# A change to a kernel

A Trainium2 kernel in raw Bass. Each change is traced through the code before it is run; then its result is given, and at the end why.

## The inputs

The reference program's inputs, by name, type and shape:

~~~text
x: float32 [8, 1024, 128]
adj: float32 [8, 1024, 1024]
L0_gnn_w_se: float32 [3, 128]
L0_gnn_b_se: float32 [3]
L0_gnn_conv1_w: float32 [128, 128, 1]
L0_gnn_bn1_g: float32 [128]
L0_gnn_bn1_b: float32 [128]
L0_gnn_bn1_m: float32 [128]
L0_gnn_bn1_v: float32 [128]
L0_gnn_conv2_w: float32 [128, 128, 17]
L0_gnn_bn2_g: float32 [128]
L0_gnn_bn2_b: float32 [128]
L0_gnn_bn2_m: float32 [128]
L0_gnn_bn2_v: float32 [128]
L0_gnn_w_msg: float32 [128, 128]
L0_gnn_b_msg: float32 [128]
L0_gnn_w_ih: float32 [384, 256]
L0_gnn_b_ih: float32 [384]
L0_gnn_w_hh: float32 [384, 128]
L0_gnn_b_hh: float32 [384]
~~~

## The kernel

This version passes the check below. Parts that the changes do not touch are left out, as marked.

~~~python
from contextlib import ExitStack
import concourse.bass as bass
from concourse import mybir
F32 = mybir.dt.float32
F32R = mybir.dt.float32r
ALU = mybir.AluOpType
ACT = mybir.ActivationFunctionType
AX = mybir.AxisListType
P = 128
TAPS = 17
PAD = TAPS // 2
GROUPS = -(-TAPS // 3)
FULL = TAPS // 3
EPS = 1e-5
KROWS = 16
ROFF = 32
SOFF = 4
BANK = 512
W_C1 = 0
W_MSG = W_C1 + P
W_SE = W_MSG + P
W_HH = W_SE + SOFF
W_IHC = W_HH + 3 * P
W_IHN = W_IHC + 3 * P
W_C2 = W_IHN + 3 * P
W_RAW = W_C2 + TAPS * P
W_U = [W_C2 + k * GROUPS * P for k in range(4)]
W_ALL = W_U[3] + FULL * P
(G1, B1, M1, V1, G2, B2, M2, V2, BI_R, BI_Z, BI_N, BH_R, BH_Z, BH_N) = range(14)
(SC1, SH1, SC2, SH2, HB_R, HB_Z, HB_N) = range(7)
def build(nc, xT, adjT, w_c1, w_msg, w_se, w_hh, w_ih, w_c2, vec, b_msg, b_se, out):
    B, D, N = xT.shape
    NC = N // P
    HALVES = N // BANK
    SLOTS = 4
    LPB = NC // SLOTS
    T = N // 2
    DW = (N + 2 * PAD - 2) // 2
    with ExitStack() as ctx:
        def sb(name, shape, dt=F32):
            return ctx.enter_context(nc.sbuf_tensor(name, shape, dt))
        def pb(name, shape):
            return ctx.enter_context(nc.psum_tensor(name, shape, F32))
        def sem(name):
            return ctx.enter_context(nc.semaphore(name))
        w_hi = sb("w_hi", [P, W_ALL], F32R)
        w_lo = sb("w_lo", [P, W_ALL], F32R)
        vecs = sb("vecs", [P, 14])
# ... lines 49 to 51 left out
        ident = sb("ident", [P, P])
# ... lines 53 to 73 left out
        n_hi = sb("n_hi", [P, N], F32R)
        n_lo = sb("n_lo", [P, N], F32R)
# ... lines 76 to 81 left out
        gates = sb("gates", [P, N + max(2 * N, W_RAW)])
        w_f = gates[:, N:N + W_RAW]
        g_r = gates[:, 0:N]
        g_z = gates[:, N:2 * N]
        g_n = gates[:, 2 * N:3 * N]
# ... lines 87 to 89 left out
        u2 = x_gate[:, 0:GROUPS * P]
        stats = sb("stats", [P, NC, 6])
# ... lines 92 to 94 left out
        rstd = sb("rstd", [P, NC])
        shift = sb("shift", [P, NC])
        ps_s = pb("ps_s", [P, N])
        ps_n = pb("ps_n", [P, N])
        ps_c = pb("ps_c", [P, N])
        ps_m = pb("ps_m", [P, N])
        CPB = BANK // (P + SOFF)
        def by_node_out(c, a, z):
            ps, c = (ps_m, c) if c < 2 * CPB else (ps_s, c - 2 * CPB)
            at = c // CPB * BANK + c % CPB * (P + SOFF)
            return ps[:, at + a:at + z]
        def by_node_in_m(a, z):
            banks = ps_m[:].rearrange("p (h n) -> p h n", h=2)[:, :, 0:CPB * (P + SOFF)]
# ... lines 108 to 110 left out
            return rest.rearrange("p (c n) -> p c n", n=P + SOFF)[:, :, a:z]
        w_first_in = sem("w_first_in"); w_conv_in = sem("w_conv_in"); w_gates_in = sem("w_gates_in"); v_in = sem("v_in"); x_in = sem("x_in"); xg_in = sem("xg_in")
        adj_in = [sem(f"adj_in{q}") for q in range(SLOTS)]
        y_out_free = sem("y_out_free")
        ident_zero = sem("ident_zero"); ident_set = sem("ident_set")
        w_hi_set = sem("w_hi_set"); w_lo_set = sem("w_lo_set"); w_step = sem("w_step"); se_zero = sem("se_zero")
        consts_set = sem("consts_set"); bn_eps = sem("bn_eps"); bn_rstd = sem("bn_rstd")
        dv_step = sem("dv_step"); dv_set = sem("dv_set"); pads_set = sem("pads_set")
        scores_ready = sem("scores_ready"); nmp_done = sem("nmp_done"); m1_ready = sem("m1_ready"); m2_ready = sem("m2_ready")
        m0_ready = sem("m0_ready"); m3_ready = sem("m3_ready")
        r_ready = sem("r_ready"); z_ready = sem("z_ready"); hn_ready = sem("hn_ready")
        in_ready = sem("in_ready"); conv1_ready = sem("conv1_ready"); by_node_ready = sem("by_node_ready")
        aug_ready = sem("aug_ready"); yT_ready = sem("yT_ready")
# ... lines 124 to 128 left out
        n_act = sem("n_act")
# ... lines 130 to 133 left out
        rn_set = sem("rn_set"); pre_n_set = sem("pre_n_set")
        p_set = sem("p_set"); q_set = sem("q_set"); y_set = sem("y_set"); stats_set = sem("stats_set")
# ... lines 136 to 140 left out
        def runs(eng, batch):
            batch(0, 0, True, False)
            with eng.Fori(0, (B - 2) // 2) as i:
                batch(i * 2 + 1, 1, False, False)
                batch(i * 2 + 2, 0, False, False)
            batch(B - 1, (B - 1) % 2, False, True)
        @block.sync
        def _(sp):
            def load_x(b, p):
                sp.dma_start(x_f[p][:], xT[b]).then_inc(x_in, 16)
# ... lines 151 to 196 left out
        def _(pe):
            def three(outs, w0, w1, rhs_hi, rhs_lo, first, last):
                w_h, w_l = w_hi[:, w0:w1], w_lo[:, w0:w1]
                for lhs, rhs, k in ((w_h, rhs_hi, 0), (w_h, rhs_lo, 1), (w_l, rhs_hi, 2)):
                    for o, r in zip(outs, rhs):
                        mm = pe.matmul(o, lhs, r, start=(first and k == 0), stop=(last and k == 2))
                return mm
            def banks(t, off=0):
                return [t[:, off + h * BANK:off + (h + 1) * BANK] for h in range(HALVES)]
            def scores(b, c):
                if c == 0:
                    pe.wait_ge(operands_set, 2 * (b + 1))
                else:
                    pe.wait_ge(exp_done, b * NC + c)
                for o, r in zip(banks(ps_s), banks(score_r)):
                    mm = pe.matmul(o, score_l[:, c * P:(c + 1) * P], r, start=True, stop=True)
                mm.then_inc(scores_ready, 1)
            def sum_messages(b, p, c, first):
                if c == 0:
                    pe.wait_ge(msg_lo_set, b + 1)
                    if not first:
                        pe.wait_ge(n_lo_set, b)
                pe.wait_ge(a_lo_set, b * NC + c + 1)
                m_h, m_l = (t[p][:, c * P:(c + 1) * P] for t in (msg_hi, msg_lo))
                a_h, a_l = banks(a_hi[c % 2]), banks(a_lo[c % 2])
                for lhs, rhs, k in ((m_h, a_h, 0), (m_h, a_l, 1), (m_l, a_h, 2)):
                    for o, r in zip(banks(ps_n), rhs):
                        mm = pe.matmul(o, lhs, r, start=(c == 0 and k == 0), stop=(c == NC - 1 and k == 2))
                mm.then_inc(nmp_done, 1)
            M2, M1, M3, M0 = (2, 2, 0, GROUPS), (1, 1, 0, GROUPS), (3, 0, 1, FULL), (0, 0, 0, GROUPS)
            conv_passes = [(m, d, at + 3 * g, g, s, g == 0 and s == 0, g == n - 1 and s == 2)
                           for m, d, at, n in (M2, M1, M3, M0) for g in range(n) for s in range(3)]
            conv_until = (12, 13, 15, 22, 36, 42, 56, len(conv_passes))
            bank_of = {1: 0, 2: 1, 0: 0, 3: 1}
            weights_of = {2: 2, 1: 3, 3: 4, 0: 5}
            def conv2(b, n0, n1, first):
                for n in range(n0, n1):
                    m, d, i, g, s, begins, ends = conv_passes[n]
                    if begins:
                        if first:
                            pe.wait_ge(w_lo_set, weights_of[m])
                        if m != 0:
                            pe.wait_ge(d_lo_set[d], b + 1)
                        if m == 2 and not first:
                            pe.wait_ge(c_sum_set[1], b)
                        if m == 1 and not first:
                            pe.wait_ge(c_sum_set[0], b)
                        if m == 3:
                            pe.wait_ge(m2_set, b + 1)
                        if m == 0:
                            pe.wait_ge(ab_set, b + 1)
                    w = (w_lo if s == 2 else w_hi)[:, W_U[m] + g * P:W_U[m] + (g + 1) * P]
                    h = (d_lo if s == 1 else d_hi)[d][:, i % 2, i // 2:i // 2 + T]
                    mm = pe.matmul(ps_c[:, bank_of[m] * T:(bank_of[m] + 1) * T], w, h, start=begins, stop=ends)
                    if ends:
                        mm.then_inc((m0_ready, m1_ready, m2_ready, m3_ready)[m], 1)
            def conv1(n, p, ps):
                pe.wait_ge(x_lo_set, n + 1)
                three(banks(ps), W_C1, W_C1 + P, banks(x_hi[p]), banks(x_lo[p]),
                      True, True).then_inc(conv1_ready, 1)
            def by_node(n, p, left_s):
                for c in range(NC):
# ... lines 259 to 265 left out
            def score_operands(n):
                pe.wait_ge(aug_set, n + 1)
                for c in range(NC):
                    mm = pe.transpose(ps_s[:, c * P:(c + 1) * P], s_aug[:, c, :], ident[:])
                mm.then_inc(aug_ready, 1)
            def gate_hn(g, p):
                for h in range(2):
                    pe.wait_ge(normed[h], g + 1)
                three(banks(ps_m), W_HH + 2 * P, W_HH + 3 * P, banks(x_hi[p]), banks(x_lo[p]),
                      True, True).then_inc(hn_ready, 1)
            def gate_rz(g, p, j, ready):
# ... lines 277 to 285 left out
                three(banks(ps_m), W_IHC + j * P, W_IHC + (j + 1) * P, banks(c_hi), banks(c_lo),
                      False, True).then_inc(ready, 1)
            def gate_r(g, p):
                pe.wait_ge(hn_act, g + 1)
                gate_rz(g, p, 0, r_ready)
            def gate_z(g, p):
                pe.wait_ge(r_act, g + 1)
                gate_rz(g, p, 1, z_ready)
            def gate_in(g):
                pe.wait_ge(z_act, g + 1)
                three(banks(ps_m), W_IHC + 2 * P, W_IHC + 3 * P, banks(c_hi), banks(c_lo), True, False)
                three(banks(ps_m), W_IHN + 2 * P, W_IHN + 3 * P, banks(n_hi), banks(n_lo),
                      False, True).then_inc(in_ready, 1)
            def turn_y(g):
                pe.wait_ge(y_set, g + 1)
                for c in range(NC):
                    mm = pe.transpose(ps_m[:, c * P:(c + 1) * P], g_n[:, c * P:(c + 1) * P], ident[:])
                mm.then_inc(yT_ready, 1)
            def batch(b, p, first, last):
                for c in range(NC):
                    n0, n1 = conv_until[c - 1] if c else 0, conv_until[c]
                    mid = (n0 + n1) // 2
                    if c == 6 and not last:
                        pe.wait_ge(ps_s_left, b + 2)
                    scores(b, c)
                    if c in (1, 2, 3, 5):
                        mid = n0 if c == 5 else n1
                    conv2(b, n0, mid, first)
                    if not first:
                        if c == 0:
                            sum_messages(b - 1, 1 - p, NC - 1, False)
                            gate_hn(b - 1, 1 - p)
                        if c == 1:
                            gate_r(b - 1, 1 - p)
                        if c == 2:
# ... lines 321 to 323 left out
                    if c == 4 and not last:
                        if not first:
                            pe.wait_ge(pre_n_set, b)
                        conv1(b + 1, 1 - p, ps_m)
                    if c == 5 and not last:
# ... lines 329 to 335 left out
                        pe.wait_ge(exp_done, (b + 1) * NC)
                        score_operands(b + 1)
                    conv2(b, mid, n1, first)
                    if c > 0:
                        sum_messages(b, p, c - 1, first)
                if first:
                    pe.wait_ge(w_lo_set, 6)
            pe.wait_ge(ident_set, 1)
            pe.wait_ge(w_lo_set, 1)
            pe.wait_ge(x_lo_set, 1)
            by_node(0, 0, None)
            conv1(0, 0, ps_c)
            pe.wait_ge(ps_s_left, 1)
            score_operands(0)
            pe.wait_ge(h_f_set, 1)
            pe.wait_ge(msg_f_set, 1)
            runs(pe, batch)
            g, p = B - 1, (B - 1) % 2
            x_h, x_l = banks(x_hi[p]), banks(x_lo[p])
            c_h, c_l = banks(c_hi), banks(c_lo)
            pe.wait_ge(exp_done, B * NC)
            three(banks(ps_s), W_HH, W_HH + P, x_h, x_l, True, False)
            gate_hn(g, p)
            sum_messages(g, p, NC - 1, False)
            pe.wait_ge(c_sum_set[0], B)
            pe.wait_ge(c_sum_set[1], B)
            three(banks(ps_c), W_HH + P, W_HH + 2 * P, x_h, x_l, True, False)
            pe.wait_ge(c_lo_set[0], B)
            pe.wait_ge(c_lo_set[1], B)
            three(banks(ps_s), W_IHC, W_IHC + P, c_h, c_l, False, False)
            three(banks(ps_c), W_IHC + P, W_IHC + 2 * P, c_h, c_l, False, False)
            pe.wait_ge(hn_act, B)
            three(banks(ps_m), W_IHC + 2 * P, W_IHC + 3 * P, c_h, c_l, True, False)
            pe.wait_ge(n_lo_set, B)
            for ps, j, ready in ((ps_s, 0, r_ready), (ps_m, 2, in_ready), (ps_c, 1, z_ready)):
                three(banks(ps), W_IHN + j * P, W_IHN + (j + 1) * P, banks(n_hi), banks(n_lo),
                      False, True).then_inc(ready, 1)
            pe.wait_ge(pre_n_set, B)
            turn_y(g)
        @block.scalar
        def _(act):
            def exps(b, c, first):
                if not (first and c < 2):
                    act.wait_ge(a_lo_set, b * NC + c - 1)
                act.wait_ge(scores_ready, b * NC + c + 1)
                act.activation(a_f[c % 2][:], ps_s[:], ACT.Exp, scale=-1.0).then_inc(exp_done, 1)
            def a_high(b, c, first):
                if not (first and c < 2):
                    act.wait_ge(nmp_done, b * NC + c - 1)
                act.wait_ge(masked, b * NC + c + 1)
                act.copy(a_hi[c % 2][:], a_f[c % 2][:]).then_inc(a_hi_set, 1)
            def x_high(n, p, reused):
                act.wait_ge(x_in, 16 * (n + 1))
                if reused:
                    act.wait_ge(z_ready, n - 1)
                act.copy(x_hi[p][:], x_f[p][:]).then_inc(x_hi_set, 1)
            def h_full(n, prev, ps):
                act.wait_ge(conv1_ready, n + 1)
                if prev:
                    act.wait_ge(d_lo_set[0], n)
                act.activation(h_f[:, PAD:PAD + N], ps[:], ACT.Relu, bias=dv[:, SH1:SH1 + 1],
                               scale=dv[:, SC1:SC1 + 1]).then_inc(h_f_set, 1)
            def d_high(n, d, prev):
                act.wait_ge(d_f_set[d], n + 1)
                if prev:
                    act.wait_ge((m0_ready, m1_ready, m2_ready)[d], n)
                act.copy(d_hi[d][:], d_f[:]).then_inc(d_hi_set[d], 1)
# ... lines 403 to 406 left out
            def msg_high(n, p, reused):
                act.wait_ge(msg_f_set, n + 1)
                if reused:
                    act.wait_ge(nmp_done, (n - 1) * NC)
                act.activation(msg_hi[p][:], msg_f, ACT.Relu).then_inc(msg_hi_set, 1)
            def both_operands(n):
                act.wait_ge(aug_ready, n + 1)
                act.copy(score_l[:], ps_s[0:KROWS, :]).then_inc(operands_set, 1)
                act.copy(score_r[:], ps_s[ROFF:ROFF + KROWS, :]).then_inc(operands_set, 1)
            def c_high(n, odd, prev):
                act.wait_ge(c_sum_set[odd], n + 1)
                if not odd:
                    act.wait_ge(c_lo_set[1], n + 1)
                elif prev:
                    act.wait_ge(c_lo_set[0], n)
                    act.wait_ge(in_ready, n)
                act.activation(c_f[:], ab[:, odd, :], ACT.Relu, bias=dv[:, SH2:SH2 + 1]).then_inc(c_f_set, 1)
                act.activation(c_hi[:, odd::2], ab[:, odd, :], ACT.Relu,
                               bias=dv[:, SH2:SH2 + 1]).then_inc(c_hi_set, 1)
            def n_high(n, prev):
                act.wait_ge(nmp_done, (n + 1) * NC)
                if prev:
                    act.wait_ge(in_ready, n)
                act.copy(n_hi[:], ps_n[:]).then_inc(n_hi_set, 1)
            def act_hn(g):
                act.wait_ge(hn_ready, g + 1)
                act.activation(g_n, ps_m[:], ACT.Identity, bias=dv[:, HB_N:HB_N + 1],
                               scale=0.5).then_inc(hn_act, 1)
            def act_r(g, ps):
                act.wait_ge(r_ready, g + 1)
                act.activation(g_r, ps[:], ACT.Tanh, bias=dv[:, HB_R:HB_R + 1],
                               scale=0.5).then_inc(r_act, 1)
            def act_z(g, ps):
                act.wait_ge(z_ready, g + 1)
                act.wait_ge(y_out_free, 16 + 32 * g)
                act.activation(g_z, ps[:], ACT.Tanh, bias=dv[:, HB_Z:HB_Z + 1],
                               scale=0.5).then_inc(z_act, 1)
            def act_n(g):
                act.wait_ge(pre_n_set, g + 1)
                act.activation(g_r, g_r, ACT.Tanh, bias=vecs[:, BI_N:BI_N + 1]).then_inc(n_act, 1)
            def norm_apply(g):
                act.wait_ge(shift_set, g + 1)
                for c in range(NC // 2, NC):
                    ins = act.activation(y_out[:, c, :], ps_m[:, c * P:(c + 1) * P], ACT.Identity,
                                         bias=shift[:, c:c + 1], scale=rstd[:, c:c + 1])
                ins.then_inc(normed[1], 1)
            def batch(b, p, first, last):
                for c in range(NC):
# ... lines 455 to 461 left out
                        msg_high(b + 1, 1 - p, not first)
                    if c == 7 and not last:
                        both_operands(b + 1)
                    a_high(b, c, first)
                    if c == 0 and not first:
                        c_high(b - 1, 0, True)
                    if c == 1:
                        d_high(b, 1, not first)
                        if not first:
                            act_r(b - 1, ps_m)
                    if c == 2:
                        if not first:
                            act_z(b - 1, ps_m)
                        if not last:
                            x_high(b + 1, 1 - p, not first)
                    if c == 3:
                        d_high(b, 0, not first)
                        copy_m2(b)
                    if c == 4 and not last:
                        h_full(b + 1, True, ps_m)
                    if c == 5 and not last:
                        d_high(b + 1, 2, True)
                    if c == 7:
                        if not first:
                            norm_apply(b - 1)
                        c_high(b, 1, not first)
            x_high(0, 0, False)
            msg_high(0, 0, False)
            act.wait_ge(dv_set, 1)
            h_full(0, False, ps_c)
            both_operands(0)
            d_high(0, 2, False)
            runs(act, batch)
            c_high(B - 1, 0, True)
            act_hn(B - 1)
            n_high(B - 1, True)
            act_r(B - 1, ps_s)
            act_z(B - 1, ps_c)
            act_n(B - 1)
            norm_apply(B - 1)
        @block.vector
        def _(dve):
            def mask(b, c):
                dve.wait_ge(exp_done, b * NC + c + 1)
                dve.wait_ge(adj_in[c % SLOTS], 16 * (b * LPB + c // SLOTS + 1))
                dve.tensor_tensor(a_f[c % 2][:], a_f[c % 2][:], adj_ring[:, c % SLOTS, :],
                                  ALU.mult).then_inc(masked, 1)
            def a_low(b, c):
                dve.wait_ge(a_hi_set, b * NC + c + 1)
                dve.tensor_tensor(a_lo[c % 2][:], a_f[c % 2][:], a_hi[c % 2][:].bitcast(F32),
                                  ALU.subtract).then_inc(a_lo_set, 1)
            def messages_and_s(n, prev, gates_before):
                if prev:
                    dve.wait_ge(aug_set, n)
                if gates_before:
                    dve.wait_ge(q_set, n - 1)
                dve.wait_ge(by_node_ready, n + 1)
                m = 2 * CPB
                msg = msg_f.rearrange("p (c d) -> p c d", c=NC)
                dve.tensor_tensor(msg[:, m:, :], by_node_in_s(0, P),
                                  bmsg[:].unsqueeze(1).to_broadcast([P, NC - m, P]), ALU.add)
                dve.tensor_tensor(s_f[:, m:, :], by_node_in_s(P, P + SOFF),
                                  bse[:].unsqueeze(1).to_broadcast([P, NC - m, SOFF]),
                                  ALU.add).then_inc(ps_s_left, 1)
                dve.tensor_tensor(s_f[:, 0:m, :].rearrange("p (h c) k -> p h c k", h=2),
                                  by_node_in_m(P, P + SOFF),
                                  bse[:].unsqueeze(1).unsqueeze(1).to_broadcast([P, 2, CPB, SOFF]),
                                  ALU.add).then_inc(s_f_set, 1)
                dve.tensor_tensor(msg[:, 0:m, :].rearrange("p (h c) d -> p h c d", h=2), by_node_in_m(0, P),
                                  bmsg[:].unsqueeze(1).unsqueeze(1).to_broadcast([P, 2, CPB, P]),
                                  ALU.add).then_inc(msg_f_set, 1)
            def msg_low(n, p):
                dve.wait_ge(msg_hi_set, n + 1)
                dve.scalar_tensor_tensor(out=msg_lo[p][:], in0=msg_f, scalar=0.0,
                                         in1=msg_hi[p][:].bitcast(F32), op0=ALU.max,
                                         op1=ALU.subtract).then_inc(msg_lo_set, 1)
            STEPS = 10
            def score_rows(n):
                def rows(a, z, right=False):
                    o = ROFF if right else 0
                    return s_aug[:, :, o + a:o + z]
                def done(ins, k):
                    ins.then_inc(s_step, 1)
                    return n * STEPS + k
                dve.wait_ge(s_f_set, n + 1)
                done(dve.tensor_tensor(s_sq[:], s_f[:], s_f[:], ALU.mult), 1)
                at_hi = done(dve.tensor_copy(rows(0, 3).bitcast(F32R), s_f[:, :, 0:3]), 2)
                dve.wait_ge(s_step, at_hi)
                at_norm = done(dve.tensor_reduce(s_norm[:], s_sq[:, :, 0:3], AX.X, ALU.add), 3)
                at_lo = done(dve.tensor_tensor(rows(3, 6).bitcast(F32R), s_f[:, :, 0:3], rows(0, 3),
                                               ALU.subtract), 4)
                dve.wait_ge(s_step, at_norm)
                at_qhi = done(dve.tensor_copy(rows(12, 13).bitcast(F32R), s_norm[:]), 5)
                dve.wait_ge(s_step, at_lo)
                done(dve.tensor_copy(rows(6, 12), rows(0, 6)), 6)
                dve.wait_ge(s_step, at_qhi)
                at_qlo = done(dve.tensor_tensor(rows(13, 14).bitcast(F32R), s_norm[:], rows(12, 13),
                                                ALU.subtract), 7)
                done(dve.tensor_scalar(rows(0, 6, True), rows(0, 6), -2.0, None, ALU.mult), 8)
                done(dve.tensor_scalar(rows(6, 9, True), rows(3, 6), -2.0, None, ALU.mult), 9)
                done(dve.tensor_scalar(rows(9, 12, True), rows(0, 3), -2.0, None, ALU.mult), 10)
                dve.wait_ge(s_step, at_qlo)
                dve.tensor_copy(rows(14, 16, True), rows(12, 14)).then_inc(aug_set, 1)
            def add_m1(n):
                dve.wait_ge(m1_ready, n + 1)
                dve.wait_ge(x_m2_set, n + 1)
                dve.scalar_tensor_tensor(out=ab[:], in0=ps_c[:, 0:T].unsqueeze(1).to_broadcast([P, 2, T]),
                                         scalar=dv[:, SC2:SC2 + 1], in1=ab[:],
                                         op0=ALU.mult, op1=ALU.add).then_inc(ab_set, 1)
            def add_m0_or_m3(n, odd):
                dve.wait_ge((m0_ready, m3_ready)[odd], n + 1)
                dve.wait_ge(ab_set, n + 1)
                dve.scalar_tensor_tensor(out=ab[:, odd, :], in0=ps_c[:, odd * T:(odd + 1) * T],
                                         scalar=dv[:, SC2:SC2 + 1], in1=ab[:, odd, :],
                                         op0=ALU.mult, op1=ALU.add).then_inc(c_sum_set[odd], 1)
            def c_even_low(n):
                dve.wait_ge(c_hi_set, 2 * (n + 1))
                dve.tensor_tensor(c_lo[:, 0::2], c_f[:], c_hi[:, 0::2].bitcast(F32),
                                  ALU.subtract).then_inc(c_lo_set[0], 1)
            def n_low(n):
                dve.wait_ge(n_hi_set, n + 1)
                dve.tensor_tensor(n_lo[:], ps_n[:], n_hi[:].bitcast(F32), ALU.subtract).then_inc(n_lo_set, 1)
            def reset_n(g):
                dve.wait_ge(r_act, g + 1)
                dve.scalar_tensor_tensor(out=g_n, in0=g_r, scalar=1.0, in1=g_n, op0=ALU.add,
                                         op1=ALU.mult).then_inc(rn_set, 1)
            def pre_n(g):
                dve.wait_ge(in_ready, g + 1)
                dve.wait_ge(rn_set, g + 1)
                dve.tensor_tensor(g_r, ps_m[:], g_n, ALU.add).then_inc(pre_n_set, 1)
            def blend_x(g):
                dve.wait_ge(z_act, g + 1)
                dve.wait_ge(pre_n_set, g + 1)
                dve.wait_ge(xg_in, 16 * (g + 1))
                dve.scalar_tensor_tensor(out=g_n, in0=g_z, scalar=3.0, in1=x_gate[:], op0=ALU.add,
                                         op1=ALU.mult).then_inc(p_set, 1)
            def blend_n(g):
                dve.wait_ge(n_act, g + 1)
                dve.wait_ge(p_set, g + 1)
                dve.scalar_tensor_tensor(out=g_z, in0=g_z, scalar=-1.0, in1=g_r, op0=ALU.add,
                                         op1=ALU.mult).then_inc(q_set, 1)
            NORM_STEPS = 6
            def norm_stats(g):
                dve.wait_ge(yT_ready, g + 1)
                for c in range(NC):
                    ins = dve.bn_stats(stats[:, c, :], ps_m[:, c * P:(c + 1) * P])
                ins.then_inc(stats_set, 1)
                me, qe, mo, qo = (stats[:, :, k] for k in (1, 2, 4, 5))
                half = P // 2
                dve.wait_ge(stats_set, g + 1)
                dve.tensor_tensor(norm_d[:], me, mo, ALU.subtract).then_inc(norm_step, 1)
                dve.tensor_tensor(norm_m[:], me, mo, ALU.add).then_inc(norm_step, 1)
                dve.tensor_tensor(norm_q[:], qe, qo, ALU.add).then_inc(norm_step, 1)
                dve.wait_ge(norm_step, NORM_STEPS * g + 2)
                dve.tensor_tensor(norm_d[:], norm_d[:], norm_d[:], ALU.mult).then_inc(norm_step, 1)
                dve.tensor_scalar(norm_m[:], norm_m[:], -0.5, None, ALU.mult).then_inc(norm_step, 1)
                dve.wait_ge(norm_step, NORM_STEPS * g + 4)
                dve.scalar_tensor_tensor(out=norm_q[:], in0=norm_d[:], scalar=half / 2, in1=norm_q[:],
                                         op0=ALU.mult, op1=ALU.add).then_inc(norm_step, 1)
                dve.wait_ge(norm_step, NORM_STEPS * g + 6)
                dve.tensor_scalar(rstd[:], norm_q[:], 1.0 / P, 4 * EPS, ALU.mult, ALU.add).then_inc(var_set, 1)
            def norm_apply(g):
                dve.wait_ge(shift_set, g + 1)
                for c in range(NC // 2):
                    ins = dve.tensor_scalar(y_out[:, c, :], ps_m[:, c * P:(c + 1) * P],
                                            rstd[:, c:c + 1], shift[:, c:c + 1], ALU.mult, ALU.add)
                ins.then_inc(normed[0], 1)
            def batch(b, p, first, last):
                for c in range(NC):
                    mask(b, c)
                    if c == 0 and not first:
                        add_m0_or_m3(b - 1, 0)
                        n_low(b - 1)
                    if c == 2 and not first:
                        reset_n(b - 1)
                    if c == 6 and not last:
                        msg_low(b + 1, 1 - p)
                    if c == 7:
                        add_m0_or_m3(b, 1)
                    a_low(b, c)
                    if c == 0 and not first:
                        c_even_low(b - 1)
                    if first and c == 0:
                        split_u(1, u1, 3)
                    if first and c == 1:
                        split_g2(4)
                    if first and c == 2:
                        split_g0(5)
                    if first and c == 3:
                        dve.wait_ge(w_gates_in, 16 * 3)
                        split_weights(W_HH, W_C2, 6)
                    if c == 3 and not first:
                        pre_n(b - 1)
                        blend_x(b - 1)
                    if c == 4:
                        if not first:
                            blend_n(b - 1)
                        add_m1(b)
                    if c == 5 and not last:
                        messages_and_s(b + 1, True, not first)
                        score_rows(b + 1)
                    if c == 6 and not first:
                        norm_stats(b - 1)
                    if c == 7 and not first:
                        norm_apply(b - 1)
            dve.memset(h_f[:, 0:PAD], 0.0)
            dve.memset(h_f[:, PAD + N:], 0.0).then_inc(pads_set, 1)
            dve.memset(s_aug[:], 0.0).then_inc(se_zero, 1)
            dve.wait_ge(se_zero, 1)
            dve.memset(s_aug[:, :, 14:16], 1.0)
            dve.memset(s_aug[:, :, ROFF + 12:ROFF + 14], 1.0)
            dve.memset(bse[:, 3:4], 0.0)
            dve.memset(w_f[:, W_SE + 3:W_SE + 4], 0.0).then_inc(se_zero, 1)
            dve.memset(norm_d[:], 0.0).then_inc(normed[0], 1)
            dve.memset(norm_m[:], 0.0).then_inc(normed[1], 1)
            dve.memset(norm_q[:], 0.0).then_inc(y_out_free, 16)
            def split_weights(w0, w1, k):
                dve.tensor_copy(w_hi[:, w0:w1], w_f[:, w0:w1]).then_inc(w_hi_set, 1)
                dve.wait_ge(w_hi_set, k)
                dve.tensor_tensor(w_lo[:, w0:w1], w_f[:, w0:w1], w_hi[:, w0:w1].bitcast(F32),
                                  ALU.subtract).then_inc(w_lo_set, 1)
            def taps(k, n):
                return w_f[:, W_C2 + k * P:].rearrange("p (g n) -> p g n", n=P)[:, 0:3 * n - 2:3, :]
            def used(w, m, n):
                return w[:, W_U[m]:W_U[m] + n * P].rearrange("p (g n) -> p g n", n=P)
            def sum_taps():
                v1, v2 = (u.rearrange("p (g n) -> p g n", n=P) for u in (u1, u2))
                dve.wait_ge(w_conv_in, 16)
                dve.tensor_tensor(v1[:, 0:FULL, :], taps(0, FULL), taps(2, FULL), ALU.add).then_inc(w_step, 1)
                dve.tensor_copy(v1[:, FULL:, :], taps(0, GROUPS)[:, FULL:, :]).then_inc(w_step, 1)
                dve.wait_ge(w_step, 2)
                dve.tensor_tensor(v2, v1, taps(1, GROUPS), ALU.subtract).then_inc(w_step, 1)
                dve.wait_ge(w_step, 3)
                dve.tensor_tensor(v1, v1, taps(1, GROUPS), ALU.add).then_inc(w_step, 1)
                dve.wait_ge(w_step, 4)
            def split_scaled(hi, lo, src, scale, k):
                dve.tensor_scalar(hi, src, scale, None, ALU.mult).then_inc(w_hi_set, 1)
                dve.wait_ge(w_hi_set, k)
                dve.scalar_tensor_tensor(out=lo, in0=src, scalar=scale, in1=hi.bitcast(F32),
                                         op0=ALU.mult, op1=ALU.subtract).then_inc(w_lo_set, 1)
            def split_u(m, u, k):
                at = slice(W_U[m], W_U[m] + GROUPS * P)
                split_scaled(w_hi[:, at], w_lo[:, at], u, 0.5, k)
            def split_g2(k):
                split_scaled(used(w_hi, 3, FULL), used(w_lo, 3, FULL), taps(2, FULL), -1.0, k)
            def split_g0(k):
                split_scaled(used(w_hi, 0, GROUPS), used(w_lo, 0, GROUPS), taps(0, GROUPS), 1.0, k)
            dve.wait_ge(se_zero, 2)
            dve.wait_ge(w_first_in, 16 * 3)
            split_weights(W_C1, W_SE + SOFF, 1)
            dve.wait_ge(x_hi_set, 1)
            dve.tensor_tensor(x_lo[0][:], x_f[0][:], x_hi[0][:].bitcast(F32), ALU.subtract).then_inc(x_lo_set, 1)
            dve.wait_ge(v_in, 16 * 3)
            dve.tensor_scalar(bn_var[:], vecs[:, V1:V2 + 1:V2 - V1], EPS, None, ALU.add).then_inc(bn_eps, 1)
            dve.wait_ge(bn_rstd, 1)
            for k, (g, b, m, sc, sh) in enumerate(((G1, B1, M1, SC1, SH1), (G2, B2, M2, SC2, SH2))):
                dve.tensor_tensor(dv[:, sc:sc + 1], vecs[:, g:g + 1], bn_var[:, k:k + 1],
                                  ALU.mult).then_inc(dv_step, 1)
                dve.wait_ge(dv_step, 2 * k + 1)
                dve.tensor_tensor(bn_var[:, k:k + 1], vecs[:, m:m + 1], dv[:, sc:sc + 1],
                                  ALU.mult).then_inc(dv_step, 1)
                dve.wait_ge(dv_step, 2 * k + 2)
                dve.tensor_tensor(dv[:, sh:sh + 1], vecs[:, b:b + 1], bn_var[:, k:k + 1], ALU.subtract)
            dve.tensor_tensor(dv[:, HB_R:HB_Z + 1], vecs[:, BI_R:BI_Z + 1], vecs[:, BH_R:BH_Z + 1],
                              ALU.add).then_inc(dv_step, 1)
            dve.wait_ge(dv_step, 5)
            dve.tensor_scalar(dv[:, HB_R:HB_Z + 1], dv[:, HB_R:HB_Z + 1], 0.5, None, ALU.mult)
            dve.tensor_scalar(dv[:, HB_N:HB_N + 1], vecs[:, BH_N:BH_N + 1], 0.5, None,
                              ALU.mult).then_inc(dv_set, 1)
            messages_and_s(0, False, False)
            score_rows(0)
            msg_low(0, 0)
            sum_taps()
            split_u(2, u2, 2)
            runs(dve, batch)
            add_m0_or_m3(B - 1, 0)
            c_even_low(B - 1)
            n_low(B - 1)
            reset_n(B - 1)
            pre_n(B - 1)
            blend_x(B - 1)
            blend_n(B - 1)
            dve.wait_ge(q_set, B)
            dve.tensor_tensor(g_n, g_n, g_z, ALU.subtract).then_inc(y_set, 1)
            norm_stats(B - 1)
            norm_apply(B - 1)
        @block.gpsimd
        def _(pool):
            pool.memset(neg_half[:], -0.5).then_inc(consts_set, 1)
            pool.memset(ident[:], 0.0).then_inc(ident_zero, 1)
            pool.wait_ge(ident_zero, 1)
            pool.affine_select(out=ident[:], in_=ident[:], compare_op=ALU.not_equal, fill=1.0, base=0,
                               pattern=[[-1, P]], channel_multiplier=1).then_inc(ident_set, 1)
            pool.wait_ge(consts_set, 1)
            pool.wait_ge(bn_eps, 1)
            pool.tensor_tensor(bn_var[:], bn_var[:], neg_half[:, 0:2], ALU.pow).then_inc(bn_rstd, 1)
            def norm_scale(g):
                pool.wait_ge(var_set, g + 1)
                pool.tensor_tensor(rstd[:], rstd[:], neg_half[:], ALU.pow).then_inc(rstd_set, 1)
                pool.wait_ge(rstd_set, g + 1)
                pool.tensor_tensor(shift[:], norm_m[:], rstd[:], ALU.mult).then_inc(shift_set, 1)
            def x_low(n, p):
                pool.wait_ge(x_hi_set, n + 1)
                pool.tensor_tensor(x_lo[p][:], x_f[p][:], x_hi[p][:].bitcast(F32),
                                   ALU.subtract).then_inc(x_lo_set, 1)
            def differences(n, d):
                pool.wait_ge({2: h_f_set, 1: d_lo_set[2], 0: d_lo_set[1]}[d], n + 1)
                a, z, op = ((0, 2, ALU.subtract), (1, 2, ALU.add), (2, 1, ALU.subtract))[d]
                at = [h_f[:, k:k + 2 * DW].rearrange("p (t q) -> p q t", q=2) for k in (a, z)]
                pool.tensor_tensor(d_f[:], at[0], at[1], op).then_inc(d_f_set[d], 1)
            def d_low(n, d):
                pool.wait_ge(d_hi_set[d], n + 1)
                pool.tensor_tensor(d_lo[d][:], d_f[:], d_hi[d][:].bitcast(F32),
                                   ALU.subtract).then_inc(d_lo_set[d], 1)
            def c_odd_low(n):
                pool.wait_ge(c_hi_set, 2 * n + 1)
                pool.tensor_tensor(c_lo[:, 1::2], c_f[:], c_hi[:, 1::2].bitcast(F32),
                                   ALU.subtract).then_inc(c_lo_set[1], 1)
            def add_x(n, p):
                pool.wait_ge(m2_set, n + 1)
                x = x_f[p][:].rearrange("p (t q) -> p q t", q=2)
                pool.tensor_tensor(ab[:, 0, :], x[:, 0, :], m2_f[:], ALU.add)
                pool.tensor_tensor(ab[:, 1, :], x[:, 1, :], m2_f[:], ALU.subtract).then_inc(x_m2_set, 1)
            def blend(g):
                pool.wait_ge(q_set, g + 1)
                pool.tensor_tensor(g_n, g_n, g_z, ALU.subtract).then_inc(y_set, 1)
            def batch(b, p, first, last):
                differences(b, 1)
                d_low(b, 1)
                differences(b, 0)
                if not last:
                    x_low(b + 1, 1 - p)
                d_low(b, 0)
                add_x(b, p)
                if not last:
                    differences(b + 1, 2)
                if not first:
                    blend(b - 1)
                if not last:
                    d_low(b + 1, 2)
                if not first:
                    norm_scale(b - 1)
                c_odd_low(b)
            pool.wait_ge(pads_set, 1)
            differences(0, 2)
            d_low(0, 2)
            runs(pool, batch)
            norm_scale(B - 1)
_ORDER = ["xT", "adjT", "w_c1", "w_msg", "w_se", "w_hh", "w_ih", "w_c2", "vec", "b_msg", "b_se"]
def kernel(**inputs):
# ... lines 812 to 833 left out
    args = [nc.dram_tensor(f"{n}_in", arrays[n].shape, F32, kind="ExternalInput").ap() for n in _ORDER]
    out = nc.dram_tensor("out", a["x"].shape, F32, kind="ExternalOutput").ap()
# ... lines 836 to 839 left out
~~~

## The check

Each version is built for the chip and then run in the instruction-level simulator with its race detector on. The run must end, and the outputs must be finite and agree with the reference within bounds. A version can fail by a data race, a semaphore race, a deadlock, NaN or inf, wrong values, a read of memory that it has not written, or a refusal by the build. The simulator fills memory that was never written with NaN and refuses most reads of bytes that still belong to an earlier tile. The race detector takes semaphore waits and drains, with what follows from them, as order. Queue order serves between TensorE's matmuls and transposes, except in the row-tile case below; on another engine it does not order a compute instruction's write after an earlier compute instruction's read, whatever the distance. It also counts as data races, when nothing orders them, two engines on one PSUM bank and 32-partition quadrant, reads included; two matmuls from different row tiles of one tiling mode into one bank and quadrant; and two Pool instructions in which different Q7 cores both read or both write the same 16 partitions, the cores being counted from each operand's start partition. A wait on an engine's compute instruction covers its earlier compute instructions. Most reads of SBUF or PSUM bytes last written under another tensor's name are refused, padding included.

## Change 1, to the kernel above

~~~diff
--- before.py
+++ after.py
@@ -16,6 +16,7 @@
 ROFF = 32
 SOFF = 4
 BANK = 512
+WARM_UP = 40
 W_C1 = 0
 W_MSG = W_C1 + P
 W_SE = W_MSG + P
@@ -98,6 +99,10 @@
         ps_n = pb("ps_n", [P, N])
         ps_c = pb("ps_c", [P, N])
         ps_m = pb("ps_m", [P, N])
+        def taps(k, n):
+            return w_f[:, W_C2 + k * P:].rearrange("p (g n) -> p g n", n=P)[:, 0:3 * n - 2:3, :]
+        def used(w, m, n):
+            return w[:, W_U[m]:W_U[m] + n * P].rearrange("p (g n) -> p g n", n=P)
         CPB = BANK // (P + SOFF)
         def by_node_out(c, a, z):
             ps, c = (ps_m, c) if c < 2 * CPB else (ps_s, c - 2 * CPB)
@@ -114,6 +119,8 @@
         y_out_free = sem("y_out_free")
         ident_zero = sem("ident_zero"); ident_set = sem("ident_set")
         w_hi_set = sem("w_hi_set"); w_lo_set = sem("w_lo_set"); w_step = sem("w_step"); se_zero = sem("se_zero")
+        w_gates_hi_set = sem("w_gates_hi_set"); w_gates_lo_set = sem("w_gates_lo_set")
+        w_g0_hi_set = sem("w_g0_hi_set"); w_g0_lo_set = sem("w_g0_lo_set")
         consts_set = sem("consts_set"); bn_eps = sem("bn_eps"); bn_rstd = sem("bn_rstd")
         dv_step = sem("dv_step"); dv_set = sem("dv_set"); pads_set = sem("pads_set")
         scores_ready = sem("scores_ready"); nmp_done = sem("nmp_done"); m1_ready = sem("m1_ready"); m2_ready = sem("m2_ready")
@@ -228,13 +235,13 @@
                            for m, d, at, n in (M2, M1, M3, M0) for g in range(n) for s in range(3)]
             conv_until = (12, 13, 15, 22, 36, 42, 56, len(conv_passes))
             bank_of = {1: 0, 2: 1, 0: 0, 3: 1}
-            weights_of = {2: 2, 1: 3, 3: 4, 0: 5}
+            weights_of = {2: (w_lo_set, 2), 1: (w_lo_set, 3), 3: (w_lo_set, 4), 0: (w_g0_lo_set, 1)}
             def conv2(b, n0, n1, first):
                 for n in range(n0, n1):
                     m, d, i, g, s, begins, ends = conv_passes[n]
                     if begins:
                         if first:
-                            pe.wait_ge(w_lo_set, weights_of[m])
+                            pe.wait_ge(*weights_of[m])
                         if m != 0:
                             pe.wait_ge(d_lo_set[d], b + 1)
                         if m == 2 and not first:
@@ -307,10 +314,13 @@
                     mid = (n0 + n1) // 2
                     if c == 6 and not last:
                         pe.wait_ge(ps_s_left, b + 2)
-                    scores(b, c)
                     if c in (1, 2, 3, 5):
                         mid = n0 if c == 5 else n1
+                    if not (first and c == 0):
+                        scores(b, c)
                     conv2(b, n0, mid, first)
+                    if first and c == 0:
+                        scores(b, c)
                     if not first:
                         if c == 0:
                             sum_messages(b - 1, 1 - p, NC - 1, False)
@@ -339,12 +349,14 @@
                     if c > 0:
                         sum_messages(b, p, c - 1, first)
                 if first:
-                    pe.wait_ge(w_lo_set, 6)
+                    pe.wait_ge(w_gates_lo_set, 1)
             pe.wait_ge(ident_set, 1)
+            for _ in range(WARM_UP):
+                pe.transpose(ps_n[:, 0:P], ident[:], ident[:])
             pe.wait_ge(w_lo_set, 1)
             pe.wait_ge(x_lo_set, 1)
+            conv1(0, 0, ps_c)
             by_node(0, 0, None)
-            conv1(0, 0, ps_c)
             pe.wait_ge(ps_s_left, 1)
             score_operands(0)
             pe.wait_ge(h_f_set, 1)
@@ -353,25 +365,30 @@
             g, p = B - 1, (B - 1) % 2
             x_h, x_l = banks(x_hi[p]), banks(x_lo[p])
             c_h, c_l = banks(c_hi), banks(c_lo)
+            n_h, n_l = banks(n_hi), banks(n_lo)
             pe.wait_ge(exp_done, B * NC)
             three(banks(ps_s), W_HH, W_HH + P, x_h, x_l, True, False)
-            gate_hn(g, p)
             sum_messages(g, p, NC - 1, False)
             pe.wait_ge(c_sum_set[0], B)
             pe.wait_ge(c_sum_set[1], B)
             three(banks(ps_c), W_HH + P, W_HH + 2 * P, x_h, x_l, True, False)
+            pe.wait_ge(n_lo_set, B)
+            three(banks(ps_s), W_IHN, W_IHN + P, n_h, n_l, False, False)
+            three(banks(ps_c), W_IHN + P, W_IHN + 2 * P, n_h, n_l, False, False)
+            three(banks(ps_n), W_IHN + 2 * P, W_IHN + 3 * P, n_h, n_l, True, False)
             pe.wait_ge(c_lo_set[0], B)
             pe.wait_ge(c_lo_set[1], B)
-            three(banks(ps_s), W_IHC, W_IHC + P, c_h, c_l, False, False)
-            three(banks(ps_c), W_IHC + P, W_IHC + 2 * P, c_h, c_l, False, False)
-            pe.wait_ge(hn_act, B)
-            three(banks(ps_m), W_IHC + 2 * P, W_IHC + 3 * P, c_h, c_l, True, False)
-            pe.wait_ge(n_lo_set, B)
-            for ps, j, ready in ((ps_s, 0, r_ready), (ps_m, 2, in_ready), (ps_c, 1, z_ready)):
-                three(banks(ps), W_IHN + j * P, W_IHN + (j + 1) * P, banks(n_hi), banks(n_lo),
-                      False, True).then_inc(ready, 1)
-            pe.wait_ge(pre_n_set, B)
-            turn_y(g)
+            three(banks(ps_s), W_IHC, W_IHC + P, c_h, c_l, False, True).then_inc(r_ready, 1)
+            gate_hn(g, p)
+            three(banks(ps_c), W_IHC + P, W_IHC + 2 * P, c_h, c_l, False, True).then_inc(z_ready, 1)
+            for h in range(2):
+                three(banks(ps_n)[h:h + 1], W_IHC + 2 * P, W_IHC + 3 * P, c_h[h:h + 1], c_l[h:h + 1],
+                      False, True).then_inc(in_ready, 1)
+            for h in range(2):
+                pe.wait_ge(y_set, B + h)
+                for c in range(h * NC // 2, (h + 1) * NC // 2):
+                    mm = pe.transpose(ps_m[:, c * P:(c + 1) * P], g_n[:, c * P:(c + 1) * P], ident[:])
+                mm.then_inc(yT_ready, 1)
         @block.scalar
         def _(act):
             def exps(b, c, first):
@@ -465,10 +482,14 @@
                     a_high(b, c, first)
                     if c == 0 and not first:
                         c_high(b - 1, 0, True)
+                    if c == 0 and first:
+                        act.wait_ge(w_gates_in, 16 * 3)
+                        act.copy(w_hi[:, W_HH:W_C2], w_f[:, W_HH:W_C2]).then_inc(w_gates_hi_set, 1)
+                        act.copy(used(w_hi, 0, GROUPS), taps(0, GROUPS)).then_inc(w_g0_hi_set, 1)
                     if c == 1:
-                        d_high(b, 1, not first)
                         if not first:
                             act_r(b - 1, ps_m)
+                        d_high(b, 1, not first)
                     if c == 2:
                         if not first:
                             act_z(b - 1, ps_m)
@@ -481,23 +502,30 @@
                         h_full(b + 1, True, ps_m)
                     if c == 5 and not last:
                         d_high(b + 1, 2, True)
-                    if c == 7:
+                    if c == 7 and not last:
                         if not first:
                             norm_apply(b - 1)
                         c_high(b, 1, not first)
             x_high(0, 0, False)
-            msg_high(0, 0, False)
             act.wait_ge(dv_set, 1)
             h_full(0, False, ps_c)
+            d_high(0, 2, False)
+            msg_high(0, 0, False)
             both_operands(0)
-            d_high(0, 2, False)
             runs(act, batch)
+            n_high(B - 1, True)
+            c_high(B - 1, 1, True)
             c_high(B - 1, 0, True)
+            norm_apply(B - 2)
+            act_r(B - 1, ps_s)
             act_hn(B - 1)
-            n_high(B - 1, True)
-            act_r(B - 1, ps_s)
             act_z(B - 1, ps_c)
-            act_n(B - 1)
+            for h in range(2):
+                half = slice(h * N // 2, (h + 1) * N // 2)
+                act.wait_ge(pre_n_set, B + h)
+                act.activation(g_r[:, half], g_r[:, half], ACT.Tanh,
+                               bias=vecs[:, BI_N:BI_N + 1]).then_inc(n_act, 1)
+            act.wait_ge(shift_set, B)
             norm_apply(B - 1)
         @block.vector
         def _(dve):
@@ -601,10 +629,11 @@
                 dve.scalar_tensor_tensor(out=g_z, in0=g_z, scalar=-1.0, in1=g_r, op0=ALU.add,
                                          op1=ALU.mult).then_inc(q_set, 1)
             NORM_STEPS = 6
-            def norm_stats(g):
-                dve.wait_ge(yT_ready, g + 1)
-                for c in range(NC):
-                    ins = dve.bn_stats(stats[:, c, :], ps_m[:, c * P:(c + 1) * P])
+            def norm_stats(g, halves=1):
+                for h in range(halves):
+                    dve.wait_ge(yT_ready, g + 1 + h)
+                    for c in range(h * NC // halves, (h + 1) * NC // halves):
+                        ins = dve.bn_stats(stats[:, c, :], ps_m[:, c * P:(c + 1) * P])
                 ins.then_inc(stats_set, 1)
                 me, qe, mo, qo = (stats[:, :, k] for k in (1, 2, 4, 5))
                 half = P // 2
@@ -636,20 +665,17 @@
                         reset_n(b - 1)
                     if c == 6 and not last:
                         msg_low(b + 1, 1 - p)
-                    if c == 7:
+                    if c == 7 and not last:
                         add_m0_or_m3(b, 1)
+                    if c == 5 and not last:
+                        messages_and_s(b + 1, True, not first)
                     a_low(b, c)
                     if c == 0 and not first:
                         c_even_low(b - 1)
                     if first and c == 0:
                         split_u(1, u1, 3)
-                    if first and c == 1:
+                    if first and c == 2:
                         split_g2(4)
-                    if first and c == 2:
-                        split_g0(5)
-                    if first and c == 3:
-                        dve.wait_ge(w_gates_in, 16 * 3)
-                        split_weights(W_HH, W_C2, 6)
                     if c == 3 and not first:
                         pre_n(b - 1)
                         blend_x(b - 1)
@@ -658,11 +684,10 @@
                             blend_n(b - 1)
                         add_m1(b)
                     if c == 5 and not last:
-                        messages_and_s(b + 1, True, not first)
                         score_rows(b + 1)
-                    if c == 6 and not first:
+                    if c == 6 and not first and not last:
                         norm_stats(b - 1)
-                    if c == 7 and not first:
+                    if c == 7 and not first and not last:
                         norm_apply(b - 1)
             dve.memset(h_f[:, 0:PAD], 0.0)
             dve.memset(h_f[:, PAD + N:], 0.0).then_inc(pads_set, 1)
@@ -680,10 +705,6 @@
                 dve.wait_ge(w_hi_set, k)
                 dve.tensor_tensor(w_lo[:, w0:w1], w_f[:, w0:w1], w_hi[:, w0:w1].bitcast(F32),
                                   ALU.subtract).then_inc(w_lo_set, 1)
-            def taps(k, n):
-                return w_f[:, W_C2 + k * P:].rearrange("p (g n) -> p g n", n=P)[:, 0:3 * n - 2:3, :]
-            def used(w, m, n):
-                return w[:, W_U[m]:W_U[m] + n * P].rearrange("p (g n) -> p g n", n=P)
             def sum_taps():
                 v1, v2 = (u.rearrange("p (g n) -> p g n", n=P) for u in (u1, u2))
                 dve.wait_ge(w_conv_in, 16)
@@ -704,8 +725,6 @@
                 split_scaled(w_hi[:, at], w_lo[:, at], u, 0.5, k)
             def split_g2(k):
                 split_scaled(used(w_hi, 3, FULL), used(w_lo, 3, FULL), taps(2, FULL), -1.0, k)
-            def split_g0(k):
-                split_scaled(used(w_hi, 0, GROUPS), used(w_lo, 0, GROUPS), taps(0, GROUPS), 1.0, k)
             dve.wait_ge(se_zero, 2)
             dve.wait_ge(w_first_in, 16 * 3)
             split_weights(W_C1, W_SE + SOFF, 1)
@@ -728,22 +747,37 @@
             dve.tensor_scalar(dv[:, HB_R:HB_Z + 1], dv[:, HB_R:HB_Z + 1], 0.5, None, ALU.mult)
             dve.tensor_scalar(dv[:, HB_N:HB_N + 1], vecs[:, BH_N:BH_N + 1], 0.5, None,
                               ALU.mult).then_inc(dv_set, 1)
+            sum_taps()
+            split_u(2, u2, 2)
             messages_and_s(0, False, False)
             score_rows(0)
             msg_low(0, 0)
-            sum_taps()
-            split_u(2, u2, 2)
             runs(dve, batch)
+            add_m0_or_m3(B - 1, 1)
             add_m0_or_m3(B - 1, 0)
+            n_low(B - 1)
+            norm_stats(B - 2)
             c_even_low(B - 1)
-            n_low(B - 1)
+            norm_apply(B - 2)
+            dve.wait_ge(hn_act, B)
             reset_n(B - 1)
-            pre_n(B - 1)
+            halves = [slice(h * N // 2, (h + 1) * N // 2) for h in range(2)]
+            dve.wait_ge(rn_set, B)
+            for h in range(2):
+                dve.wait_ge(in_ready, B + h)
+                dve.tensor_tensor(g_r[:, halves[h]], ps_n[:, halves[h]], g_n[:, halves[h]],
+                                  ALU.add).then_inc(pre_n_set, 1)
+            dve.wait_ge(pre_n_set, B + 1)
             blend_x(B - 1)
-            blend_n(B - 1)
-            dve.wait_ge(q_set, B)
-            dve.tensor_tensor(g_n, g_n, g_z, ALU.subtract).then_inc(y_set, 1)
-            norm_stats(B - 1)
+            for h in range(2):
+                dve.wait_ge(n_act, B + h)
+                dve.wait_ge(p_set, B)
+                dve.scalar_tensor_tensor(out=g_z[:, halves[h]], in0=g_z[:, halves[h]], scalar=-1.0,
+                                         in1=g_r[:, halves[h]], op0=ALU.add, op1=ALU.mult).then_inc(q_set, 1)
+                dve.wait_ge(q_set, B + h)
+                dve.tensor_tensor(g_n[:, halves[h]], g_n[:, halves[h]], g_z[:, halves[h]],
+                                  ALU.subtract).then_inc(y_set, 1)
+            norm_stats(B - 1, 2)
             norm_apply(B - 1)
         @block.gpsimd
         def _(pool):
@@ -787,7 +821,15 @@
                 pool.tensor_tensor(g_n, g_n, g_z, ALU.subtract).then_inc(y_set, 1)
             def batch(b, p, first, last):
                 differences(b, 1)
+                if first:
+                    pool.wait_ge(w_gates_hi_set, 1)
+                    pool.tensor_tensor(w_lo[:, W_HH:W_C2], w_f[:, W_HH:W_C2],
+                                       w_hi[:, W_HH:W_C2].bitcast(F32), ALU.subtract).then_inc(w_gates_lo_set, 1)
                 d_low(b, 1)
+                if first:
+                    pool.wait_ge(w_g0_hi_set, 1)
+                    pool.tensor_tensor(used(w_lo, 0, GROUPS), taps(0, GROUPS),
+                                       used(w_hi, 0, GROUPS).bitcast(F32), ALU.subtract).then_inc(w_g0_lo_set, 1)
                 differences(b, 0)
                 if not last:
                     x_low(b + 1, 1 - p)
@@ -799,9 +841,11 @@
                     blend(b - 1)
                 if not last:
                     d_low(b + 1, 2)
-                if not first:
+                if not first and not last:
                     norm_scale(b - 1)
                 c_odd_low(b)
+                if last:
+                    norm_scale(b - 1)
             pool.wait_ge(pads_set, 1)
             differences(0, 2)
             d_low(0, 2)
~~~

### Trace

**1. Hunks, in order.**
- `WARM_UP`. `taps`/`used` hoisted to builder scope. Four new semaphores for the gate weights and tap group 0.
- PE: `weights_of` becomes pairs. In the first batch at c = 0, `conv2` precedes `scores`. The end-of-first wait becomes `w_gates_lo_set`. 40 warm-up transposes go to ps_n. `conv1` precedes `by_node`.
- PE tail: reordered; the n gate accumulates in ps_n; in_ready, y_set and yT_ready go by halves.
- ACT: high parts of the gate and g0 weights at first c = 0; `act_r` before `d_high` at c = 1; last c = 7 work moved to the tail; preamble reordered; tail tanh by halves.
- DVE: `messages_and_s` before `a_low` at c = 5; splits removed; `sum_taps` earlier; last-batch add and norm moved to the tail; halved tail.
- Pool: low parts of the moved weights; `norm_scale(B-2)` after `c_odd_low` in the last batch.

**2. Warm-up.** `pe.transpose(ps_n[:, 0:P], ident[:], ident[:])` follows `pe.wait_ge(ident_set, 1)`, so ident is written. The next ps_n write is `sum_messages` at c = 0 with start=True, also on TensorE, where the Trainium skill's PSUM page says writes land in issue order. No engine reads ps_n in between.

**3. Weight counts.** The remaining `w_hi_set`/`w_lo_set` increments are split_weights 1, u2 2, u1 3, g2 4. They match k and `weights_of` 2, 3, 4. No printed wait for 5 or 6 survives; most of the sync block is left out, and no claim is made about it.

**4. Does ACT read taps before the DMA lands?** It waits only on `w_gates_in`, while `taps(0, GROUPS)` arrives under `w_conv_in`. `a_high(0, 0)` stands before the copy and waits for masked ≥ 1. DVE's first `mask` is issued after `sum_taps`, which holds `dve.wait_ge(w_conv_in, 16)`. The arrival is therefore ordered. The shape is right: 0:16:3 gives 6 groups, as does `used`.

**5. Pool and PE use of those weights.** Pool waits `w_gates_hi_set` 1 and `w_g0_hi_set` 1, then writes w_lo. PE waits `w_g0_lo_set` 1 at M0 and `w_gates_lo_set` 1 at the end of the first batch. Pool touches SBUF only, from partition 0 in every operand; its F32R output form is that of `x_low`.

w_f shares bytes with g_z and g_n. `act_hn(0)` overwrites g_n after `hn_ready`, and by then PE has waited for w_lo_set 4 and both new low-part semaphores. All w_f readers are covered.

**6. First-batch progress.** PE at c = 0 runs passes 0..5, needing w_lo_set 2 and d_lo_set[2] 1. DVE reaches `split_u(2)` without needing scores. ACT runs `h_full(0)`, then `d_high(0, 2)`; Pool supplies `differences(0, 2)` from h_f_set and then d_low. Scores then need operands_set 2 through `both_operands`, after `msg_high`. `msg_high` needs DVE messages, which need `by_node`, already ahead on PE. Pool's wait for `w_gates_hi_set` needs ACT c = 0, hence scores(0, 0), which need nothing later from Pool. M1 begins at pass 18, in PE c = 3, after Pool can finish d_low(0, 1). There is no cycle in the printed lines.

**7. `sum_taps` before `messages_and_s(0)`: can messages overwrite u1?** The line defining u1 is left out. In the version before, `sum_taps` wrote u1 after `msg_low` and `score_rows`, with no wait on their completion. Had u1 overlapped msg_f, the detector would have refused the write after `msg_low`'s read, and that version passes. u2 is x_gate, not a message operand. A wait for w_step 4 precedes `split_u`.

**8. ACT c = 1 swap.** `act_r(b-1)` waits r_ready b. PE reaches `gate_r` at c = 1 after passes 0..12, which are M2 and use d = 2 only. M1 needs d_lo_set[1] at c = 3. Delaying `d_high(b, 1)` blocks nothing that `act_r` needs. gate_rz is partly left out; its own waits are unchanged.

**9. DVE c = 5.** `messages_and_s(b+1)` now precedes `a_low(b, 5)`. `by_node(b+1)` sits around PE c = 5 in lines left out. exps(b, 5) needs a_lo_set 8b+4, already given. `a_low(b, 5)` is needed by sum_messages(b, 5) at PE c = 6 and by exps(b, 7), both later. `gates_before` waits q_set b, incremented at c = 4. No cycle appears.

**10. Tail order.** DVE: add odd, add even, `n_low`, `norm_stats(B-2)`, `c_even_low`, `norm_apply(B-2)`. ACT: `n_high`, odd c, even c, `norm_apply(B-2)`, `act_r`, `act_hn`, `act_z`. Pool: `c_odd_low`, then `norm_scale(B-2)`.
- ACT odd c needs c_sum_set[1] B, DVE's first tail line.
- Even c needs `c_odd_low`, which Pool runs before `norm_scale`.
- `shift_set` B-1 needs var_set from `norm_stats(B-2)`, before `c_even_low`.
- PE's r_ready stands before `gate_hn`, so `act_r` is not held by normed.
- `gate_hn` needs normed ≥ B on both; one initial increment plus norm_apply 0..B-2 gives B.

The chain finishes. `act_z` waits y_out_free 16+32(B-1), fed by stores of batches up to B-2, whose data are already normed.

**11. ps_n as n-gate accumulator.** The overwrite follows `pe.wait_ge(n_lo_set, B)`; `n_low` itself waited n_hi_set, so both ps_n readers are done. in_ready stood at B-1; the halves make it B and B+1, matching `dve.wait_ge(in_ready, B + h)`. While DVE reads columns 0..511, bank 0, PE writes 512..1023, bank 1. No bank is shared.

**12. g_n, g_r, g_z.** `act_r` now precedes `act_hn`, so r_act no longer implies g_n; `dve.wait_ge(hn_act, B)` closes that. rn_set B covers the g_n read and the g_r rewrite. `blend_x` overwrites all of g_n only after pre_n_set B+1. ACT waits pre_n_set B+h; n_act reaches B, then B+1. p_set B precedes the g_z write, and q_set B+h precedes the g_n subtraction.

**13. Turn and stats by halves.** Pool left y_set at B-1; that increment is ordered through turn_y(B-2) and yT_ready. DVE makes B and B+1. PE transposes c = 0..3 into ps_m bank 0, then 4..7 into bank 1. `norm_stats(B-1, 2)` waits yT_ready B and B+1, so bn_stats on bank 0 never meets a PE write there. act_hn's read of ps_m precedes y_set through hn_act. rstd's earlier readers are ordered by normed through gate_hn. ACT `norm_apply` takes bank 1, DVE bank 0.

**14. Weighing.** No fault was found in printed lines. The riskiest new access is the reuse of ps_n for the n gate with halves in flight, closed by `pe.wait_ge(n_lo_set, B)` and the `in_ready` counts. Next is ACT's tap read, closed by masked. Residual doubt lies in the unseen sync, by_node and u1 lines. The forecast is a pass.

Verdict before the run: it passes the check (chance of passing: 86 in 100).

### Result

The version passed the check.

## Why change 1 passed

A near version failed with a data race:

~~~text
RaceCondition: Single-core race (core 0)
WRITE(gates) without proper synchronization with prior op WRITE(gates) which is DVE instruction #491, but this WRITE is only synchronized with DVE instructions through #490.
Prior Instruction I-2543 : DVE TensorScalarPtr wait:S[r_act]>=8 out=[dt.float32@gates_set+2048:[[4612, 128], [1, 1024]]] in=[dt.float32@gates_set:[[4612, 128], [1, 1024]], 1, dt.float32@gates_set+2048:[[4612, 128], [1, 1024]]] op0=AluOpType.add reverse0=False op1=AluOpType.mult reverse1=False apply_transpose=False is_tensor_scalar_addr=False is_scalar_tensor_tensor=True is_tensor_tensor_scan=False negate_second_output=False  update:S[rn_set]++1
[cut]
~~~

From that version to this one:

~~~diff
--- before.py
+++ after.py
@@ -760,4 +760,5 @@
             c_even_low(B - 1)
             norm_apply(B - 2)
+            dve.wait_ge(hn_act, B)
             reset_n(B - 1)
             halves = [slice(h * N // 2, (h + 1) * N // 2) for h in range(2)]
~~~

The weakest place is g_n in the tail. Before the change, ACT ran `act_hn` ahead of `act_r`, and PE waited `pe.wait_ge(hn_act, B)` before the final gate matmuls, so the wait on `r_act` in `reset_n` also covered the `act_hn` write. In the loop, `gate_r` waits `hn_act` before `r_ready` is given, so `r_act` covers that write there too. The change sends `r_ready` before `gate_hn` and runs `act_r` before `act_hn`, so `r_act` no longer covers that write. `dve.wait_ge(hn_act, B)` ahead of `reset_n(B - 1)` restores the order.

The near version differs only by that line. Its message names I-2543, a DVE instruction waiting `r_act` >= 8 and writing `gates` from 2048 for 1024 columns: g_n, `gates[:, 2 * N:3 * N]`, with N = 1024. That is `reset_n`. The other write is cut off; it is likely `act_hn`, ordered through PE's `normed` wait only after `norm_apply(B - 2)`, likely #490.

The deciding rule comes from the check: waits and what follows from them give order, and a wait on an engine's compute instruction covers its earlier compute instructions. The ps_n reuse holds through `pe.wait_ge(n_lo_set, B)`, the `in_ready` counts and a bank per half.

The trace in hindsight. The forecast was right. Step 12 decided it: it saw that `act_r` now precedes `act_hn` and named the `hn_act` wait, the one line the near version lacks. Step 14 ranked the ps_n reuse as riskiest; the only failure shown is at g_n. Step 7 inferred u1's place from the earlier pass, its definition being left out; steps 3, 8, 9 and 10 touch left-out sync, `gate_rz`, `by_node` or store lines. The pass settles those doubts for the simulator only; a chip was not run.

To carry over. When a tail is reordered so that one engine's instruction moves ahead of another on its queue, list each wait on the moved instruction's semaphore and check which earlier reads and writes it used to cover; each such access that conflicts with a later one and that no other wait or drain, with what follows from it, still orders needs an order of its own, here a wait.
